# A change to a kernel

A Trainium2 kernel in raw Bass. Each change is traced through the code before it is run; then its result is given, and at the end why.

## The inputs

The reference program's inputs, by name, type and shape:

~~~text
x: float32 [32, 256, 512]
ctx_512: float32 [32, 256, 256]
L0_xattn_Wq: float32 [512, 512]
L0_xattn_bq: float32 [512]
L0_xattn_Wk: float32 [256, 512]
L0_xattn_bk: float32 [512]
L0_xattn_Wv: float32 [256, 512]
L0_xattn_bv: float32 [512]
L0_xattn_gamma: float32 [512]
L0_xattn_beta: float32 [512]
L1_xattn_Wq: float32 [512, 512]
L1_xattn_bq: float32 [512]
L1_xattn_Wk: float32 [256, 512]
L1_xattn_bk: float32 [512]
L1_xattn_Wv: float32 [256, 512]
L1_xattn_bv: float32 [512]
L1_xattn_Wo: float32 [512, 512]
L1_xattn_bo: float32 [512]
~~~

## The kernel

This version passes the check below. Parts that the changes do not touch are left out, as marked.

~~~python
from contextlib import ExitStack
import concourse.bass as bass
from concourse import mybir
F32 = mybir.dt.float32
F32R = mybir.dt.float32r
ALU = mybir.AluOpType
ACT = mybir.ActivationFunctionType
AX_X = mybir.AxisListType.X
P = 128
BANKS = 8
LOWEST = -3.4028235e38
EPS = 1e-6
FRONT = {"xT", "cT", "rb", "y", "s0", "rs", "wc", "pr"}
def tiles(name, n):
    return [(name, k) for k in range(n)]
STEADY = (tiles("xT", 4) + tiles("cT", 2) + tiles("y", 2) + tiles("nT", 4) + tiles("rb", 1) + tiles("s0", 2)
          + tiles("y1", 2) + [("wc", 0), ("rs", 0), ("wc", 1)] + tiles("s1", 2) + tiles("pr", 2) + tiles("pt", 2)
          + [("pr", 2), ("pc", 0), ("pr", 3), ("pc", 1)] + tiles("out", 4))
PREP0 = tiles("wqT0", 4) + tiles("wkT0", 2) + tiles("wqk0", 2) + tiles("u0", 1)
PREP1A = tiles("wqT1", 4) + tiles("wkT1", 2)
PREP1B = tiles("wvT1", 2) + tiles("wqk1", 2) + tiles("q1", 1)
PREP1C = [("u1", 0), ("wvo", 0), ("bo1", 0), ("wvo", 1)]
PREP_BANKS = (7, 0, 1, 2, 3, 4, 5, 6, 7) + (0, 1, 2, 3, 4, 5) + (6, 7, 2, 3, 6) + (3, 6, 4, 7)
def place_banks():
    bank, turn = {}, 0
    for t in STEADY:
        if t[0] in ("rb", "rs"):
            bank[t] = (turn + (3 if t[0] == "rb" else 4)) % BANKS
        else:
            bank[t] = turn % BANKS
            turn += 1
    bank.update(zip(PREP0 + PREP1A + PREP1B + PREP1C, PREP_BANKS))
    return bank
BANK = place_banks()
def front_only(order):
    return [t for t in order if t[0] in FRONT]
def insert_after(order, tile, extra):
    at = order.index(tile) + 1
    return order[:at] + extra + order[at:]
FIRST = insert_after(insert_after(insert_after(front_only(STEADY), ("y", 1), PREP1A), ("s0", 1), PREP1B),
                     ("pr", 3), PREP1C)
FIRST = PREP0 + FIRST
LATE = (2, 3)
BANK["late", 2], BANK["late", 3] = 0, 1
BEFORE_LAST = [t for t in STEADY if t[0] != "out" or t[1] not in LATE]
LAST = insert_after([t for t in STEADY if t[0] not in FRONT], ("y1", 1), [("late", 2)])
LAST = insert_after(LAST, ("s1", 1), [("late", 3)])
class Iteration:
    def __init__(self, pairs, known, j=None):
        self.pairs, self.known, self.j = pairs, known, j
        self.front = j is not None or known < pairs
        self.back = j is not None or known > 0
        self.parity = known % 2
        self.before_last, self.last = j is None and known == pairs - 1, j is None and known == pairs
    def times(self, per, plus):
        return self.known * per + plus if self.j is None else self.j * (2 * per) + (self.known * per + plus)
    def loads(self):
        n = 16 * (self.known // 2 + 1)
        return n if self.j is None else self.j * 16 + n
    def next_loads(self):
        n = 16 * ((self.known + 1) // 2 + 1)
        return n if self.j is None else self.j * 16 + n
    @property
    def more(self):
        return self.j is not None or self.known < self.pairs - 1
    def fill(self, tile):
        b = BANK[tile]
        def upto(order, end):
            return sum(1 for t in order[:end] if BANK[t] == b)
        if self.j is None and self.known == 0:
            return upto(FIRST, FIRST.index(tile) + 1)
        first, steady = upto(FIRST, len(FIRST)), upto(STEADY, len(STEADY))
        if self.last:
            before = first + (self.known - 2) * steady + upto(BEFORE_LAST, len(BEFORE_LAST))
            return before + upto(LAST, LAST.index(tile) + 1)
        return self.times(steady, first - steady + upto(STEADY, STEADY.index(tile) + 1))
def two_cross_attentions(nc, x, ctx, wq0, bq0, wk0, bk0, wv0, bv0, gamma, beta,
                         wq1, bq1, wk1, bk1, wv1, bv1, wo1, bo1, out):
    S, T, D = x.shape
    M, C = ctx.shape[1:]
    PAIRS = S // 2
    KD, KC = D // P, C // P
    J = 2 * T // P
    RT, RM = T // P, M // P
    SCALE = float(D) ** -0.5
# ... lines 86 to 89 left out
    with ExitStack() as whole:
        def sb(name, shape, dt=F32, scope=whole):
            return scope.enter_context(nc.sbuf_tensor(name, shape, dt))
        def pair(name, shape, scope=whole):
            return sb(name + "_hi", shape, F32R, scope), sb(name + "_lo", shape, F32R, scope)
        def sem(name):
            return whole.enter_context(nc.semaphore(name))
        psum = [whole.enter_context(nc.psum_tensor(f"bank{b}", [P, 512], F32)) for b in range(BANKS)]
        ident = sb("ident", [P, P])
        ones_r = sb("ones_r", [P, P], F32R)
        WQK = [pair("wqk0", [P, KD, C]), pair("wqk1", [P, KD, C])]
        WV0 = pair("wv0", [P, KC, D])
        WVO = pair("wvo", [P, KC, D])
# ... lines 103 to 105 left out
        bv0_rows = sb("bv0_rows", [P, D], F32R)
# ... lines 107 to 110 left out
        XN = [sb("x_even", [P, J, D]), sb("x_odd", [P, J, D])]
# ... lines 112 to 114 left out
        XT = pair("xT", [P, KD, J * P])
        Y = pair("y", [P, KC, J * P])
        E0 = sb("e0", [P, 2, RM, T])
        N = sb("n", [P, J, D])
# ... lines 119 to 123 left out
        RB = sb("rb", [P, J * P])
# ... lines 125 to 140 left out
        W = pair("w", [P, 2, RM, T])
        WC = pair("wc", [P, 2, KC, T])
        CT, CN = [CT_even, CT_odd], [CN_even, CN_odd]
# ... lines 144 to 159 left out
        NT = pair("nT", [P, KD, J * P])
        Y1 = pair("y1", [P, KC, J * P])
        PT = pair("pt", [P, 2, RM, T])
        PC = pair("pc", [P, 2, KC, T])
        E1 = sb("e1", [P, 2, RT, M])
        R = sb("r", [P, J, D])
# ... lines 166 to 170 left out
        ROWS = 4
        rows_in_or_stored = sem("rows_in_or_stored")
        wq0_loaded = [sem(f"wq0_block{k}_loaded") for k in range(KD)]
        loaded = {n: sem(f"{n}_loaded") for n in
                  ("wk0", "wv0", "rows0", "rows1", "cols", "wq1", "wk1", "wv1", "wo1")}
        ident_ready, consts_ready, zeroed = sem("ident_ready"), sem("consts_ready"), sem("zeroed")
        wv0_hi, wv0_ready, gscale_ready = sem("wv0_rounded"), sem("wv0_ready"), sem("gscale_ready")
        dots_ready, u_ready, c_ready = sem("dots_ready"), sem("u_ready"), sem("c_ready")
# ... lines 179 to 185 left out
        bv0_ready = sem("bv0_rows_ready")
# ... lines 187 to 192 left out
        def at(tile):
            return psum[BANK[tile]]
        def wait_filled(eng, it, name, k=0):
            eng.wait_ge(filled[BANK[name, k]], it.fill((name, k)))
        def wait_emptied(eng, it, name, k=0):
            eng.wait_ge(emptied[BANK[name, k]], it.fill((name, k)))
        before_last = Iteration(PAIRS, PAIRS - 1)
        def residual_of(it):
            return XN[1 - before_last.parity] if it.last else R
        def run(eng, iteration):
            iteration(Iteration(PAIRS, 0))
            with eng.Fori(0, (PAIRS - 2) // 2) as j:
                iteration(Iteration(PAIRS, 1, j))
                iteration(Iteration(PAIRS, 2, j))
            iteration(Iteration(PAIRS, PAIRS - 1))
            iteration(Iteration(PAIRS, PAIRS))
        @block.sync
        def _(sp):
            def known_early(it, value):
                if it.j is not None:
                    sp.compute_val(value)
                return value
            def rows_of(t, start):
                return t[bass.ds(start, J * P), :].rearrange("(j p) d -> p j d", p=P)
            def by_partition(v):
                return v.rearrange("(k p) -> p k", p=P)
# ... lines 219 to 270 left out
        def _(pe):
            def begin(it, name, k=0):
                n = it.fill((name, k))
                if it.j is not None or n > 1:
                    pe.wait_ge(emptied[BANK[name, k]], n - 1)
                return at((name, k))
            def end(mm, name, k=0):
                mm.then_inc(filled[BANK[name, k]], 1)
            def passes(w, m):
                return ((w[0], m[0]), (w[0], m[1]), (w[1], m[0]))
            def product(dst, terms, last=True, first=True):
                for n, (w, m) in enumerate(terms):
                    mm = pe.matmul(dst, w, m, start=first and n == 0, stop=last and n == len(terms) - 1)
                return mm
            def transposes(it, name, k, blocks):
                dst = begin(it, name, k)
                for n, src in enumerate(blocks):
                    mm = pe.transpose(dst[:, n * P:(n + 1) * P], src, ident[:])
                end(mm, name, k)
# ... lines 290 to 302 left out
            def spread(it, name, columns):
                transposes(it, name, 0, [columns[:, k:k + 1].to_broadcast([P, P]) for k in range(KD)])
            def transpose_kv(it, name, w, arrived):
                pe.wait_ge(arrived, 16)
                for g in range(2):
                    transposes(it, name, g, [w[:, c, e * P:(e + 1) * P]
                                             for e in (2 * g, 2 * g + 1) for c in range(KC)])
            def warm_up():
                for _ in range(5):
                    pe.matmul(psum[0][:], ones_r[:], ones_r[:, 0:1].to_broadcast([P, 512]), start=True, stop=True)
# ... lines 313 to 325 left out
            def prepare1a(it):
                pe.wait_ge(loaded["wq1"], 16)
                for e in range(KD):
                    transposes(it, "wqT1", e, [wq1_sb[:, k, e * P:(e + 1) * P] for k in range(KD)])
                transpose_kv(it, "wkT1", wk1_sb, loaded["wk1"])
            def prepare1b(it):
                transpose_kv(it, "wvT1", wv1_sb, loaded["wv1"])
                weight_products(it, 1, wqT1, wkT1)
                pe.wait_ge(dots_ready, (KD + KC + 1) + KD)
                spread(it, "q1", betaq)
# ... lines 336 to 349 left out
            def transpose_inputs(it):
                xn = XN[it.parity]
                pe.wait_ge(x_loaded[it.parity], it.loads())
                for k in range(KD):
                    transposes(it, "xT", k, [xn[:, j, k * P:(k + 1) * P] for j in range(J)])
                pe.wait_ge(ctx_loaded, it.times(16, 16))
                for c in range(KC):
                    transposes(it, "cT", c, [ctxn[:, j, c * P:(c + 1) * P] for j in range(J)])
            def transpose_n(it):
                pe.wait_ge(n_ready, it.times(J, 0))
                for k in range(KD):
                    transposes(it, "nT", k, [N[:, j, k * P:(k + 1) * P] for j in range(J)])
            def project(it, name, source, wqk, src):
                dst = [begin(it, name, c) for c in range(KC)]
                for k in range(KD):
                    wait_emptied(pe, it, source, k)
                    for c in range(KC):
                        w = [h[:, k, c * P:(c + 1) * P] for h in wqk]
                        mm = product(dst[c][:], passes(w, [h[:, k, :] for h in src]),
                                     first=k == 0, last=k == KD - 1)
                        if k == KD - 1:
                            end(mm, name, c)
            def spread_r0(it):
                pe.wait_ge(r0s_ready, it.times(1, 1))
                spread(it, "rb", r0s)
# ... lines 375 to 396 left out
                    dst = begin(it, "s1", b)
                    for tt in range(RT):
                        t0 = b * T + tt * P
                        terms = []
                        for c in range(KC):
                            terms += passes([h[:, c, t0:t0 + P] for h in Y1],
                                            [h[:, c, b * M:(b + 1) * M] for h in ct])
                        mm = product(dst[:, tt * M:(tt + 1) * M], terms)
                    end(mm, "s1", b)
            def weigh(it, name, b, cn, probs):
                dst = begin(it, name, b)
                for ct in range(KC):
                    terms = []
                    for mt in range(RM):
                        terms += passes([h[:, b * RM + mt, ct * P:(ct + 1) * P] for h in cn],
                                        [h[:, b, mt, :] for h in probs])
                    mm = product(dst[:, ct * T:(ct + 1) * T], terms)
                end(mm, name, b)
            def weigh0(it, b):
                pe.wait_ge(w_lo, it.times(2 * RM, (b + 1) * RM))
                if b == 0:
                    pe.wait_ge(cn_lo, it.times(1, 1))
                weigh(it, "wc", b, CN[it.parity], W)
            def row_sums(it):
                pe.wait_ge(w_lo_added, it.times(1, 1))
                dst = begin(it, "rs")
                end(product(dst[:], [(ones_r[:], W[0][:, :, mt, :]) for mt in range(RM)] + [(ones_r[:], w_lo_sum)]),
                    "rs")
            def transpose_probs(it, b):
                wait_emptied(pe, it, "s1", b)
                transposes(it, "pt", b, [E1[:, b, tt, mt * P:(mt + 1) * P] for mt in range(RM) for tt in range(RT)])
            def apply(it, name, j, source, left, right, extra=()):
                b, tt = divmod(j, RT)
                if tt == 0:
                    wait_emptied(pe, before_last if name == "late" else it, source, b)
                dst = begin(it, name, j)
                terms = []
                for ct in range(KC):
                    terms += passes([h[:, b, ct, tt * P:(tt + 1) * P] for h in left], [h[:, ct, :] for h in right])
                end(product(dst[:], terms + list(extra)), name, j)
            def predict(it, j):
                apply(it, "pr", j, "wc", WC, WV0, extra=[(rs_cut[:, j * P:(j + 1) * P], bv0_rows[:])])
            def iteration(it):
                begin_it = it.j is None and it.known == 0
                if begin_it:
                    prepare0(it)
                if it.front:
                    transpose_inputs(it)
                    project(it, "y", "xT", WQK[0], XT)
                if begin_it:
                    prepare1a(it)
                if it.back:
                    transpose_n(it)
                if it.front:
                    spread_r0(it)
                    scores0(it)
                if begin_it:
                    prepare1b(it)
                if it.back:
                    project(it, "y1", "nT", WQK[1], NT)
                if it.last:
                    apply(it, "late", 2, "pc", PC, WVO)
                if it.front:
                    weigh0(it, 0)
                    row_sums(it)
                    weigh0(it, 1)
                if it.back:
                    scores1(it)
                if it.last:
                    apply(it, "late", 3, "pc", PC, WVO)
                if it.front:
                    if begin_it:
                        pe.wait_ge(wv0_ready, 1)
                        pe.wait_ge(bv0_ready, 4)
                    wait_emptied(pe, it, "rs")
                    predict(it, 0)
                    predict(it, 1)
                if it.back:
                    transpose_probs(it, 0)
                    transpose_probs(it, 1)
                for b in range(2):
                    if it.front:
                        predict(it, 2 + b)
                    if it.back:
                        wait_emptied(pe, it, "pt", b)
                        weigh(it, "pc", b, CN[1 - it.parity], PT)
                if begin_it:
                    prepare1c(it)
                if it.back:
                    for j in range(LATE[0] if it.before_last else J):
                        apply(it, "out", j, "pc", PC, WVO)
            pe.wait_ge(consts_ready, 1)
            warm_up()
            run(pe, iteration)
        @block.scalar
        def _(act):
            def round_bank(it, name, k, dst, bias=None):
                wait_filled(act, it, name, k)
                if bias is not None:
                    i = act.activation(dst, at((name, k))[:], ACT.Identity, bias=bias)
                else:
                    i = act.activation(dst, at((name, k))[:], ACT.Copy)
                i.then_inc(hi[name] if name in hi else prep_hi, 1)
            def copy_bank(it, name, k, dst):
                wait_filled(act, it, name, k)
                act.activation(dst, at((name, k))[:], ACT.Copy).then_inc(emptied[BANK[name, k]], 1)
            def two(t, g):
                return t[:, 2 * g:2 * g + 2, :].rearrange("p k c -> p (k c)")
            def round_weights(it, L, k, scale):
                g, h = divmod(k, 2)
                wait_filled(act, it, f"wqk{L}", g)
                act.activation(WQK[L][0][:, k, :], at((f"wqk{L}", g))[:, h * C:(h + 1) * C], ACT.Copy,
                               scale=scale).then_inc(prep_hi, 1)
            def prepare0(it):
                for e in (0, 2):
                    copy_bank(it, "wqT0", e, wqT0[:, e, :])
                copy_bank(it, "wkT0", 0, two(wkT0, 0))
                for k in range(KD):
                    round_weights(it, 0, k, SCALE)
                copy_bank(it, "u0", 0, u_b[0][:])
                act.wait_ge(c_ready, 1)
            def prepare1a(it):
                for e in range(KD):
                    copy_bank(it, "wqT1", e, wqT1[:, e, :])
                for g in range(2):
                    copy_bank(it, "wkT1", g, two(wkT1, g))
            def prepare1b(it):
                for g in range(2):
                    copy_bank(it, "wvT1", g, two(wvT1, g))
                act.wait_ge(gscale_ready, 1)
                for k in range(KD):
                    round_weights(it, 1, k, gscale[:, k:k + 1])
            def cut_v0(it):
                act.wait_ge(loaded["wv0"], 16)
                act.activation(WV0[0][:], wv0_sb[:], ACT.Copy).then_inc(wv0_hi, 1)
            def prepare1c(it):
                copy_bank(it, "u1", 0, u_b[1][:])
                act.wait_ge(c_ready, 2)
                for c in range(KC):
                    round_bank(it, "wvo", c, WVO[0][:, c, :])
            def softmax0(it):
                for b in range(2):
                    act.wait_ge(neg0_ready, it.times(2, b + 1))
                    for mt in range(RM):
                        q = b * RM + mt
                        if mt == RM - 1:
                            wait_emptied(act, it, "s0", b)
                        e = act.activation(E0[:, b, mt, :], E0[:, b, mt, :], ACT.Exp, scale=-1.0,
                                           bias=neg0[:, q:q + 1], accum_out=sum0[:, q:q + 1])
                    e.then_inc(exp0_ready, 1)
                for b in range(2):
                    act.wait_ge(rinv0_ready, it.times(2, b + 1))
                    for mt in range(RM):
                        q = b * RM + mt
                        act.activation(W[0][:, b, mt, :], E0[:, b, mt, :], ACT.Copy,
                                       scale=rinv0[:, q:q + 1]).then_inc(hi["w"], 1)
            def softmax1(it):
                for b in range(2):
                    for tt in range(RT):
                        q = b * RT + tt
                        act.wait_ge(neg1_ready, it.times(J, q + 1 - J))
                        e = act.activation(E1[:, b, tt, :], at(("s1", b))[:, tt * M:(tt + 1) * M], ACT.Exp,
                                           bias=neg1[:, q:q + 1], accum_out=sum1[:, q:q + 1])
                    e.then_inc(emptied[BANK["s1", b]], 1)
            def place_bv0():
                act.wait_ge(rows_in_or_stored, 16 * ROWS)
                act.activation(rs_cut[:], bv0_b[:], ACT.Copy).then_inc(hi["rs"], 1)
                act.wait_ge(consts_ready, 3)
                for row in (0, 2 * P // 4):
                    act.activation(bv0_rows[row:row + 1, :], bv0_b[row:row + 1, :], ACT.Copy).then_inc(bv0_ready, 1)
            def row_terms(it, blocks):
                for j in blocks:
                    act.wait_ge(prod_ready, it.times(J, j + 1 - J))
                    act.activation(prod[j % 2][:], prod[j % 2][:], ACT.Copy,
                                   accum_out=r1[:, j:j + 1]).then_inc(r1_ready, 1)
            def shifted_row_terms(it):
                act.wait_ge(r1_ready, it.times(J, 0))
                act.activation(r1s[:], r1[:], ACT.Identity, bias=ccol[1][:, KC:KC + 1]).then_inc(r1s_ready, 1)
            def next_row_terms0(it):
                for j in range(J):
                    act.wait_ge(xprod_ready, it.times(J, j + 1))
                    act.activation(xprod[:, j, :], xprod[:, j, :], ACT.Copy,
                                   accum_out=r0[:, j:j + 1]).then_inc(r0_ready, 1)
                act.wait_ge(r0_ready, it.times(J, 2 * J))
                act.activation(r0s[:], r0[:], ACT.Identity, bias=ccol[0][:, KC:KC + 1]).then_inc(r0s_ready, 1)
            def halves(t, b):
                return t[:, b].rearrange("p k t -> p (k t)")
            def iteration(it):
                begin_it = it.j is None and it.known == 0
                if begin_it:
                    prepare0(it)
                if it.front:
                    for k in range(KD):
                        round_bank(it, "xT", k, XT[0][:, k, :])
                    for c in range(KC):
                        round_bank(it, "cT", c, CT[it.parity][0][:, c, :])
                    act.wait_ge(ctx_loaded, it.times(16, 16))
                    act.activation(CN[it.parity][0][:], ctxn[:], ACT.Copy).then_inc(hi["cn"], 1)
                    if begin_it:
                        cut_v0(it)
                        place_bv0()
                if it.back:
                    row_terms(it, (0, 1))
                if it.front:
                    for c in range(KC):
                        round_bank(it, "y", c, Y[0][:, c, :], bias=ccol[0][:, c:c + 1])
                if begin_it:
                    prepare1a(it)
                if it.back:
                    for k in range(KD):
                        round_bank(it, "nT", k, NT[0][:, k, :])
                if it.front:
                    copy_bank(it, "rb", 0, RB[:])
                if it.back:
                    row_terms(it, (2, 3))
                    shifted_row_terms(it)
                if it.front:
                    softmax0(it)
                if begin_it:
                    prepare1b(it)
                if it.back:
                    for c in range(KC):
                        round_bank(it, "y1", c, Y1[0][:, c, :], bias=ccol[1][:, c:c + 1])
                if it.front:
                    round_bank(it, "wc", 0, halves(WC[0], 0))
                    if begin_it:
                        act.wait_ge(bv0_ready, 4)
                    round_bank(it, "rs", 0, rs_cut[:])
                    round_bank(it, "wc", 1, halves(WC[0], 1))
                if it.back:
                    softmax1(it)
                if begin_it:
                    prepare1c(it)
                if it.back:
                    for b in range(2):
                        round_bank(it, "pt", b, halves(PT[0], b))
                    for b in range(2):
                        round_bank(it, "pc", b, halves(PC[0], b))
                if it.more:
                    next_row_terms0(it)
            run(act, iteration)
        @block.vector
        def _(dve):
            counted = {"prep": 0, "dots": 0}
            def low(it, name, k, dst, high, bias=None, per=0, back=0):
                dve.wait_ge(hi[name], it.times(per, k + 1 - back * per))
                src = at((name, k))[:]
                if bias is not None:
                    i = dve.scalar_tensor_tensor(dst, src, bias, high.bitcast(F32), ALU.add, ALU.subtract)
                else:
                    i = dve.tensor_tensor(dst, src, high.bitcast(F32), ALU.subtract)
                i.then_inc(emptied[BANK[name, k]], 1)
            def low_weights(it, name, k, parts, bank_parts, scales):
                counted["prep"] += len(parts)
                dve.wait_ge(prep_hi, counted["prep"])
                for (high, lo), src, scale in zip(parts, bank_parts, scales):
                    i = dve.scalar_tensor_tensor(lo, src, scale, high.bitcast(F32), ALU.mult, ALU.subtract)
                i.then_inc(emptied[BANK[name, k]], 1)
            def low_wqk(it, L, scale_of):
                for g in range(KD // 2):
                    bank = at((f"wqk{L}", g))
                    low_weights(it, f"wqk{L}", g, [[h[:, 2 * g + n, :] for h in WQK[L]] for n in range(2)],
                                [bank[:, n * C:(n + 1) * C] for n in range(2)],
                                [scale_of(2 * g + n) for n in range(2)])
            def dot(dst, a, b):
                n = counted["dots"]
                counted["dots"] += 1
                if n >= J:
                    dve.wait_ge(dots_ready, n - J + 1)
                i = dve.tensor_tensor_reduce(N[:, n % J, :], a, b, 1.0, 0.0, ALU.mult, ALU.add, dst)
                i.then_inc(dots_ready, 1)
            def dots_done():
                dve.wait_ge(dots_ready, counted["dots"])
            def wq_bk(L, wq, bk):
                for k in range(KD):
                    dot(dots[L][:, k:k + 1], wq[:, k, :], bk[:])
            def wk_bq(L, wk, bq, bk):
                for c in range(KC):
                    dot(dots[L][:, KD + c:KD + c + 1], wk[:, c, :], bq[:])
                dot(dots[L][:, KD + KC:], bk[:], bq[:])
                dots_done()
                dve.tensor_scalar(ccol[L], dots[L][:, KD:], SCALE, None, ALU.mult).then_inc(c_ready, 1)
            def prepare0(it):
                for e in (1, 3):
                    wait_filled(dve, it, "wqT0", e)
                    dve.tensor_copy(wqT0[:, e, :], at(("wqT0", e))[:]).then_inc(emptied[BANK["wqT0", e]], 1)
                wait_filled(dve, it, "wkT0", 1)
                dve.tensor_copy(wkT0[:, 2:4, :].rearrange("p k c -> p (k c)"), at(("wkT0", 1))[:])\
                   .then_inc(emptied[BANK["wkT0", 1]], 1)
                dve.wait_ge(loaded["rows0"], 16 * 2)
                dve.wait_ge(loaded["wk0"], 16)
                wk_bq(0, wk0_sb, bq0_b, bk0_b)
                for k in range(KD):
                    dve.wait_ge(wq0_loaded[k], 16)
                wq_bk(0, wq0_sb, bk0_b)
                dots_done()
                dve.tensor_scalar(terms[0][:, :KD], dots[0][:, :KD], SCALE, None, ALU.mult).then_inc(u_ready, 1)
                low_wqk(it, 0, lambda k: SCALE)
            def prepare1a(it):
                dve.wait_ge(loaded["cols"], 16 * 2)
                dve.tensor_scalar(gscale[:], gamma_col[:], SCALE, None, ALU.mult).then_inc(gscale_ready, 1)
                dve.wait_ge(rows_in_or_stored, 16 * ROWS)
                dve.tensor_tensor(bo1_b[:], bo1_b[:], beta_b[:], ALU.add).then_inc(beta_added, 1)
            def cut_v0(it):
                dve.wait_ge(wv0_hi, 1)
                dve.tensor_tensor(WV0[1][:], wv0_sb[:], WV0[0][:].bitcast(F32), ALU.subtract).then_inc(wv0_ready, 1)
                dve.wait_ge(hi["rs"], 1)
                for row in (P // 4, 3 * P // 4):
                    dve.tensor_tensor(bv0_rows[row:row + 1, :], bv0_b[row:row + 1, :],
                                      rs_cut[row:row + 1, :].bitcast(F32), ALU.subtract).then_inc(bv0_ready, 1)
            def row_terms1(it):
                dve.wait_ge(loaded["wq1"], 16)
                dve.wait_ge(loaded["rows1"], 16 * 2)
                wq_bk(1, wq1_sb, bk1_b)
                dots_done()
                dve.wait_ge(gscale_ready, 1)
                dve.tensor_tensor(terms[1][:, :KD], dots[1][:, :KD], gscale[:], ALU.mult).then_inc(u_ready, 1)
                wait_filled(dve, it, "q1")
                dve.tensor_tensor(bq1_b[:], at(("q1", 0))[:], bq1_b[:], ALU.add).then_inc(emptied[BANK["q1", 0]], 1)
            def beta_wq1(it):
                dve.wait_ge(rows_in_or_stored, 16 * ROWS)
                for e in range(KD):
                    wait_emptied(dve, it, "wqT1", e)
                    dot(betaq[:, e:e + 1], wqT1[:, e, :], beta_b[:])
                dots_done()
            def prepare1b(it):
                low_wqk(it, 1, lambda k: gscale[:, k:k + 1])
            def column_terms1(it):
                wait_emptied(dve, it, "q1")
                dve.wait_ge(loaded["wk1"], 16)
                wk_bq(1, wk1_sb, bq1_b, bk1_b)
            def finish_beta(it):
                dve.wait_ge(beta_added, 1)
                wait_filled(dve, it, "bo1")
                dve.tensor_tensor(beta_b[:], at(("bo1", 0))[:], bo1_b[:], ALU.add)\
                   .then_inc(emptied[BANK["bo1", 0]], 1)
            def prepare1c(it):
                for c in range(KC):
                    low_weights(it, "wvo", c, [[h[:, c, :] for h in WVO]], [at(("wvo", c))[:]], [1.0])
            def first_row_terms0():
                dve.wait_ge(x_loaded[0], 16)
                wait_emptied(dve, Iteration(PAIRS, 0), "u0")
                for j in range(J):
                    if j:
                        dve.wait_ge(r0_ready, j)
                    dve.tensor_tensor_reduce(RB[:], XN[0][:, j, :], u_b[0][:], 1.0, 0.0, ALU.mult,
                                             ALU.add, r0[:, j:j + 1]).then_inc(r0_ready, 1)
                dve.wait_ge(r0_ready, J)
                dve.tensor_scalar(r0s[:], r0[:], ccol[0][:, KC:KC + 1], None, ALU.add).then_inc(r0s_ready, 1)
            def maxima0(it):
                for b in range(2):
                    if b == 0:
                        wait_emptied(dve, it, "rb")
                    wait_filled(dve, it, "s0", b)
                    dve.memset(waited[:, b:b + 1], 0.0)
                    for mt in range(RM):
                        q = b * RM + mt
                        i = dve.tensor_tensor_reduce(E0[:, b, mt, :], at(("s0", b))[:, mt * T:(mt + 1) * T],
                                                     RB[:, b * T:(b + 1) * T], -1.0, -LOWEST, ALU.add, ALU.min,
                                                     neg0[:, q:q + 1])
                        i.then_inc(*((emptied[BANK["s0", b]], 1) if mt == RM - 1 else (neg0_ready, 1)))
            def maxima1(it):
                dve.wait_ge(r1s_ready, it.times(1, 0))
                for b in range(2):
                    wait_filled(dve, it, "s1", b)
                    q = slice(b * RT, (b + 1) * RT)
                    dve.tensor_reduce(negmx1[:, q], at(("s1", b))[:].rearrange("p (t m) -> p t m", t=RT), AX_X,
                                      ALU.max, negate=True).then_inc(negmx1_ready, 1)
                    dve.wait_ge(negmx1_ready, it.times(2, b - 1))
                    for q in range(b * RT, (b + 1) * RT):
                        dve.tensor_scalar(neg1[:, q:q + 1], negmx1[:, q:q + 1], r1s[:, q:q + 1], r1s[:, q:q + 1],
                                          ALU.subtract, ALU.add).then_inc(neg1_ready, 1)
            def normalise0(it):
                for b in range(2):
                    dve.wait_ge(exp0_ready, it.times(2, b + 1))
                    q = slice(b * RM, (b + 1) * RM)
                    dve.reciprocal(rinv0[:, q], sum0[:, q]).then_inc(rinv0_ready, 1)
                for b in range(2):
                    for mt in range(RM):
                        q = b * RM + mt
                        dve.wait_ge(hi["w"], it.times(2 * RM, q + 1))
                        dve.scalar_tensor_tensor(W[1][:, b, mt, :], E0[:, b, mt, :], rinv0[:, q:q + 1],
                                                 W[0][:, b, mt, :].bitcast(F32), ALU.mult, ALU.subtract)\
                           .then_inc(w_lo, 1)
            def output(it, j, name="out", pair_of=None):
                wait_filled(dve, it, name, j)
                dve.wait_ge(resid_ready, (pair_of or it).times(J, j + 1 - J))
                r = residual_of(pair_of or it)
                dve.scalar_tensor_tensor(r[:, j, :], at((name, j))[:], rinv1[:, j:j + 1], r[:, j, :],
                                         ALU.mult, ALU.add).then_inc(emptied[BANK[name, j]], 1)
            def norm_and_output(it):
                xn = XN[it.parity]
                def add(j):
                    wait_filled(dve, it, "pr", j)
                    dve.tensor_tensor(xn[:, j, :], at(("pr", j))[:], xn[:, j, :], ALU.add)\
                       .then_inc(emptied[BANK["pr", j]], 1)
                def statistics(j):
                    wait_emptied(dve, it, "pr", j)
                    dve.bn_stats(stats[:, j, :], xn[:, j, :]).then_inc(stats_ready, 1)
                def aggregate(b):
                    for j in range(b * RT, (b + 1) * RT):
                        dve.bn_aggr(mv[:, j, :], stats[:, j, :]).then_inc(mv_ready, 1)
                    dve.wait_ge(mv_ready, it.times(J, (b + 1) * RT))
                    q = slice(b * RT, (b + 1) * RT)
                    dve.tensor_scalar(var_eps[:, q], mv[:, q, 1], EPS, None, ALU.add).then_inc(var_ready, 1)
                def normalise(j):
                    dve.wait_ge(rstd_ready, it.times(2, j // RT + 1))
                    dve.tensor_scalar(N[:, j, :], xn[:, j, :], mv[:, j, 0:1], rstd[:, j:j + 1], ALU.subtract,
                                      ALU.mult).then_inc(n_ready, 1)
                def cut_pc(b):
                    low(it, "pc", b, halves(PC[1], b), halves(PC[0], b), per=2, back=1)
                def cut_pt(b):
                    low(it, "pt", b, halves(PT[1], b), halves(PT[0], b), per=2, back=1)
                if it.front:
                    add(0)
                    statistics(0)
                    add(1)
                if it.back:
                    cut_pt(0)
                    cut_pt(1)
                if it.front:
                    statistics(1)
                if it.back:
                    wait_emptied(dve, it, "s1", 1)
                    if it.last:
                        wait_emptied(dve, it, "late", 3)
                    dve.reciprocal(rinv1[:], sum1[:]).then_inc(rinv1_ready, 1)
                if it.front:
                    dve.wait_ge(stats_ready, it.times(J, RT))
                    add(2)
                    aggregate(0)
                    statistics(2)
                if it.back:
                    cut_pc(0)
                if it.front:
                    if it.back:
                        wait_filled(dve, it, "nT", KD - 1)
                        dve.wait_ge(scaled_ready, it.times(J, 0))
                    normalise(0)
                    normalise(1)
                    add(3)
                    statistics(3)
                if it.before_last:
                    dve.wait_ge(stats_ready, it.times(J, J))
                    aggregate(1)
                if it.back:
                    cut_pc(1)
                if it.before_last:
                    normalise(2)
                    normalise(3)
                if it.back:
                    dve.wait_ge(rinv1_ready, it.times(1, 0))
                    output(it, 0)
                    if it.front and not it.before_last:
                        dve.wait_ge(stats_ready, it.times(J, J))
                    output(it, 1)
                if it.front and not it.before_last:
                    if not it.back:
                        dve.wait_ge(stats_ready, it.times(J, J))
                    aggregate(1)
                    if not it.back:
                        finish_beta(it)
                if it.back and not it.before_last:
                    output(it, 2)
                if it.front and not it.before_last:
                    normalise(2)
                    normalise(3)
                if it.back and not it.before_last:
                    output(it, 3)
            def halves(t, b):
                return t[:, b].rearrange("p k t -> p (k t)")
            def iteration(it):
                begin_it = it.j is None and it.known == 0
                if begin_it:
                    prepare0(it)
                if it.front:
                    for k in range(KD):
                        low(it, "xT", k, XT[1][:, k, :], XT[0][:, k, :], per=KD)
                    for c in range(KC):
                        low(it, "cT", c, CT[it.parity][1][:, c, :], CT[it.parity][0][:, c, :], per=KC)
                    if begin_it:
                        first_row_terms0()
                    for c in range(KC):
                        low(it, "y", c, Y[1][:, c, :], Y[0][:, c, :], bias=ccol[0][:, c:c + 1], per=KC)
                if begin_it:
                    prepare1a(it)
                    cut_v0(it)
                if it.back:
                    for k in range(KD):
                        low(it, "nT", k, NT[1][:, k, :], NT[0][:, k, :], per=KD, back=1)
                if it.front:
                    maxima0(it)
                if begin_it:
                    beta_wq1(it)
                if it.front:
                    normalise0(it)
                if begin_it:
                    row_terms1(it)
                if it.back:
                    for c in range(KC):
                        low(it, "y1", c, Y1[1][:, c, :], Y1[0][:, c, :], bias=ccol[1][:, c:c + 1], per=KC, back=1)
                if it.front:
                    low(it, "wc", 0, halves(WC[1], 0), halves(WC[0], 0), per=2)
                    dve.wait_ge(hi["rs"], it.times(1, 2))
                    dve.tensor_tensor(rs_cut[P // 2:, :], at(("rs", 0))[P // 2:, :],
                                      rs_cut[P // 2:, :].bitcast(F32), ALU.subtract)\
                        .then_inc(emptied[BANK["rs", 0]], 1)
                    low(it, "wc", 1, halves(WC[1], 1), halves(WC[0], 1), per=2)
# ... lines 905 to 918 left out
        def _(pool):
            pool.memset(ones_r[:].bitcast(F32), 1.0).then_inc(consts_ready, 1)
            pool.memset(ident[:], 0.0).then_inc(ident_ready, 1)
            pool.wait_ge(ident_ready, 1)
            pool.affine_select(out=ident[:], in_=ident[:], compare_op=ALU.not_equal, fill=1.0, base=0,
                               pattern=[[-1, P]], channel_multiplier=1).then_inc(ident_ready, 1)
            pool.memset(minus_half[:], -0.5).then_inc(consts_ready, 1)
            pool.memset(bv0_rows[:].bitcast(F32), 0.0).then_inc(consts_ready, 1)
            pool.wait_ge(consts_ready, 2)
            def cut_ctx(it):
                pool.wait_ge(hi["cn"], it.times(1, 1))
                pool.tensor_tensor(CN[it.parity][1][:], ctxn[:], CN[it.parity][0][:].bitcast(F32), ALU.subtract)\
                    .then_inc(cn_lo, 1)
            def bv_wo():
                pool.wait_ge(loaded["wo1"], 16)
                pool.wait_ge(loaded["cols"], 16 * 2)
                pool.wait_ge(u_ready, 2)
                pool.tensor_tensor(wq1_sb[:], wo1_sb[:], bv1_col[:].unsqueeze(2).to_broadcast([P, KD, D]), ALU.mult)\
                    .then_inc(bvwo_ready, 1)
                for half in (2, 1):
                    pool.wait_ge(bvwo_ready, 3 - half)
                    pool.tensor_tensor(wq1_sb[:, 0:half, :], wq1_sb[:, 0:half, :], wq1_sb[:, half:2 * half, :],
                                       ALU.add).then_inc(bvwo_ready, 1)
            def rstds(it):
                for b in range(2):
                    pool.wait_ge(var_ready, it.times(2, b + 1))
                    q = slice(b * RT, (b + 1) * RT)
                    pool.tensor_tensor(rstd[:, q], var_eps[:, q], minus_half[:, q], ALU.pow).then_inc(rstd_ready, 1)
            def row_products(it, blocks):
                for j in blocks:
                    pool.wait_ge(n_ready, it.times(J, j + 1 - J))
                    if j >= 2:
                        pool.wait_ge(r1_ready, it.times(J, j - 1 - J))
                    pool.tensor_tensor(prod[j % 2][:], N[:, j, :], u_b[1][:], ALU.mult).then_inc(prod_ready, 1)
            def next_column_products(it):
                if it.j is None and it.known == 0:
                    wait_emptied(pool, it, "u0")
                wait_filled(pool, it, "y", KC - 1)
                pool.wait_ge(x_loaded[1 - it.parity], it.next_loads())
                for j in range(J):
                    pool.tensor_tensor(xprod[:, j, :], XN[1 - it.parity][:, j, :], u_b[0][:], ALU.mult)\
                        .then_inc(xprod_ready, 1)
            def add_w_lo(it):
                pool.wait_ge(w_lo, it.times(2 * RM, 2 * RM))
                pool.tensor_tensor(w_lo_sum.rearrange("p (b t) -> p b t", b=2), W[1][:, :, 0, :].bitcast(F32),
                                   W[1][:, :, 1, :].bitcast(F32), ALU.add).then_inc(w_lo_added, 1)
            def scale_n(it):
                if not it.last:
                    pool.wait_ge(rows_in_or_stored, it.times(16, 16 * (ROWS - 1)))
                r = residual_of(it)
                for j in range(J):
                    pool.wait_ge(n_ready, it.times(J, j + 1 - J))
                    pool.tensor_tensor(r[:, j, :], N[:, j, :], gamma_b[:], ALU.mult).then_inc(scaled_ready, 1)
            def add_beta(it, blocks):
                r = residual_of(it)
                for j in blocks:
                    pool.wait_ge(scaled_ready, it.times(J, j + 1 - J))
                    pool.tensor_tensor(r[:, j, :], r[:, j, :], beta_b[:], ALU.add).then_inc(resid_ready, 1)
# ... lines 977 to 996 left out
            def guarded(it):
                if it.j is None and it.known == 0:
                    iteration(it)
                    wait_emptied(pool, it, "u1")
                    wait_emptied(pool, it, "bo1")
                else:
                    iteration(it)
            run(pool, guarded)
_INS = ['x', 'ctx_512', 'L0_xattn_Wq', 'L0_xattn_bq', 'L0_xattn_Wk', 'L0_xattn_bk', 'L0_xattn_Wv', 'L0_xattn_bv',
        'L0_xattn_gamma', 'L0_xattn_beta', 'L1_xattn_Wq', 'L1_xattn_bq', 'L1_xattn_Wk', 'L1_xattn_bk',
        'L1_xattn_Wv', 'L1_xattn_bv', 'L1_xattn_Wo', 'L1_xattn_bo']
def kernel(**inputs):
# ... lines 1009 to 1014 left out
    for name in _INS:
        a = _np.ascontiguousarray(inputs[name])
        arrays[f"in_{name}_dram"] = a
        args.append(nc.dram_tensor(f"in_{name}_dram", a.shape, _mybir.dt.from_np(a.dtype), kind="ExternalInput").ap())
    args.append(nc.dram_tensor("out_0_dram", inputs['x'].shape, _mybir.dt.float32, kind="ExternalOutput").ap())
# ... lines 1020 to 1023 left out
~~~

## The check

Each version is built for the chip and then run in the instruction-level simulator with its race detector on. The run must end, and the outputs must be finite and agree with the reference within bounds. A version can fail by a data race, a semaphore race, a deadlock, NaN or inf, wrong values, a read of memory that it has not written, or a refusal by the build. The simulator fills memory that was never written with NaN and refuses most reads of bytes that still belong to an earlier tile.

## Change 1, to the kernel above

~~~diff
--- before.py
+++ after.py
@@ -594,7 +594,6 @@
                     act.activation(CN[it.parity][0][:], ctxn[:], ACT.Copy).then_inc(hi["cn"], 1)
                     if begin_it:
                         cut_v0(it)
-                        place_bv0()
                 if it.back:
                     row_terms(it, (0, 1))
                 if it.front:
@@ -602,6 +601,7 @@
                         round_bank(it, "y", c, Y[0][:, c, :], bias=ccol[0][:, c:c + 1])
                 if begin_it:
                     prepare1a(it)
+                    place_bv0()
                 if it.back:
                     for k in range(KD):
                         round_bank(it, "nT", k, NT[0][:, k, :])
~~~

### Trace

1. Hunk one removes `place_bv0()` from ACT's first iteration, where it stood after `cut_v0(it)` and before the `y` rounds. Hunk two calls it after ACT's `prepare1a(it)`, before the `rb` copy. Touched: `rs_cut`, `bv0_b`, `bv0_rows` rows 0 and 64, semaphores `hi["rs"]`, `bv0_ready`, and the waits on `rows_in_or_stored` (64) and `consts_ready` (3). No bank, shape or index changes.

2. Does the move close a cycle? DVE's `cut_v0` does `dve.wait_ge(hi["rs"], 1)`, so DVE now waits for ACT's `prepare1a`, which waits for PE's `wqT1` (banks 0 to 3) and `wkT1` (banks 4, 5). PE's `begin` for these needs the earlier tiles of those banks emptied: `xT` 0..3 on banks 0..3 and `cT` 0, 1 on 4, 5. Both are emptied by DVE's `low` calls, which precede `cut_v0`. PE also waits on `loaded["wq1"]` and `loaded["wk1"]`; the SP lines are left out. DVE's `maxima0` already waited for `rb`, which PE fills after its `prepare1a`, so most of this dependency existed before. The printed lines show no cycle.

3. Do the semaphore counts still work? `hi["rs"]` gets 1 from `place_bv0` and 2 from `round_bank(it, "rs", 0, ...)`, both on ACT and in that order still. DVE waits for 1, later for 2. `bv0_ready` gets two increments from ACT and two from DVE; ACT waits for 4 before overwriting `rs_cut`, and PE waits for 4 before reading `bv0_rows`. These waits hold. For `rows_in_or_stored` at 64, stores come only after outputs that need ACT's later work, so the value is still met by the row loads.

4. Are `rs_cut` and `bv0_b` safe at the later time? DVE reads both in `cut_v0` after low `y`, as before, so their contents had to survive to that point already. DVE's later `maxima0` begins with `wait_emptied(dve, it, "rb")`, and ACT's `rb` copy follows `place_bv0`. ACT's reads therefore precede that DVE work. No conflict appears here.

5. Who initialises `bv0_rows`, and which writers must follow it? Pool runs `pool.memset(bv0_rows[:].bitcast(F32), 0.0).then_inc(consts_ready, 1)`, the third `consts_ready` increment, over all 128 partitions. ACT writes rows 0 and 64 after `act.wait_ge(consts_ready, 3)`, so ACT is ordered.

6. DVE writes rows 32 and 96 (`for row in (P // 4, 3 * P // 4)`). Its waits in `cut_v0` are `wv0_hi` at 1 and `hi["rs"]` at 1; neither is `consts_ready`. Does `hi["rs"]` imply the memset? In `place_bv0` the order is: wait 64, activation on `rs_cut` with the `hi["rs"]` increment, then `act.wait_ge(consts_ready, 3)`. The increment comes before the wait, so it carries no knowledge of the memset.

7. What ordered DVE before the change? ACT's `y` rounds came after `place_bv0`, hence after the wait for 3. DVE's `low(it, "y", ...)` waits for `hi["y"]` at 1 and 2, before `cut_v0`. That chain was memset, `consts_ready` 3, ACT, `hi["y"]`, DVE. After the change the `y` rounds precede the wait for 3, and so do the `prepare1a` copies. The chain is gone.

8. Is there another chain? PE's printed wait is `consts_ready` at 1, which the `ones_r` memset can supply. Ident readiness comes from `affine_select`, issued before the `bv0_rows` memset. PE's `cn_lo` wait is in `weigh0`, later than everything DVE has observed at `cut_v0`; `bvwo_ready` comes from `bv_wo`, which needs `u_ready` 2, which DVE raises only in `row_terms1`, after `cut_v0`. DVE's waits on `loaded`, `dots_ready` and `filled` give no edge from the `bv0_rows` memset in printed code. SP's lines, PE's `prepare0` and part of the DVE tail are left out and are not assumed to supply one.

9. Does time alone separate them? The Trainium skill states that engines run in parallel and synchronise only through semaphores, and that unsynchronised access to the same memory is a hazard. The early memset probably lands first, so values would probably be right, but two engines write partitions 32 and 96 with no ordering edge.

10. Weighed: counts, banks and deadlock paths close. The fault is the Pool memset of `bv0_rows` against DVE's writes of rows 32 and 96, unordered on every schedule by the printed waits. The forecast is a data race. The remaining doubt is an unseen wait that restores the edge.

Verdict before the run: it fails with a data race (chance of passing: 17 in 100).

### Result

The version failed with a data race.

~~~text
RaceCondition: Single-core race (core 0)
WRITE(bv0_rows) without proper synchronization with prior op WRITE(bv0_rows) which is Pool instruction #10, but this WRITE is only synchronized with Pool instructions through #8.
Prior Instruction I-2843 :  PL Memset out=[dt.float32@bv0_rows_set:[[512, 128], [1, 512]]] mode=Const constant=0  update:S[consts_ready]++1
Current Instruction I-2222 : DVE TensorTensor wait:S[rs_hi_ready]>=1 out=[dt.float32r@bv0_rows_set+16384:[[512, 1], [1, 512]]] in=[dt.float32@bv0_b_set+16384:[[512, 1], [1, 512]], dt.float32@rs_cut_set+16384:[[512, 1], [1, 512]]] op=AluOpType.subtract  update:S[bv0_rows_ready]++1
~~~

## Trying a fix

Steps 6 and 7 found this fault. The prior op, Pool instruction #10, is the `bv0_rows` memset; the DVE write at offset 16384, row 32, waits only for `rs_hi_ready` and knows Pool through #8. DVE needs its own wait for the third `consts_ready` increment, which also covers row 96.

~~~diff
--- before.py
+++ after.py
@@ -702,4 +702,5 @@
                 dve.tensor_tensor(WV0[1][:], wv0_sb[:], WV0[0][:].bitcast(F32), ALU.subtract).then_inc(wv0_ready, 1)
                 dve.wait_ge(hi["rs"], 1)
+                dve.wait_ge(consts_ready, 3)
                 for row in (P // 4, 3 * P // 4):
                     dve.tensor_tensor(bv0_rows[row:row + 1, :], bv0_b[row:row + 1, :],
~~~

The third `consts_ready` increment belongs to the `bv0_rows` memset, so both DVE row writes now follow it. Pool issues that memset near its start and behind no wait on DVE or ACT, so the added wait should close no cycle, and it changes no count. The moved call remains. The remaining risk is a second ordering that the old place of `place_bv0()` supplied, perhaps for memory shared in left-out lines; that seems small. Chance of passing: 90 in 100.

The patched version passed the check.

The run confirms that the count of 3 is reached and that no second ordering fault shows; the patched version was not run on a chip. The patch cures the fault and keeps the move. It gives up no legal overlap. Putting ACT's `act.wait_ge(consts_ready, 3)` before the `rs_cut` activation would also serve, untested.

## Why change 1 failed

The rule that decides the case is that a semaphore carries only what its poster had waited for or done before posting. The Trainium skill's architecture page says that engines meet only through semaphores and that unsynchronised access to the same memory is a real hazard.

Before the change ACT's `y` rounds followed `place_bv0`, and DVE's `low` for `y` waited for `hi["y"]` ahead of `cut_v0`.

On a chip a late memset would zero the low parts of the bias in those rows; the early memset makes this improbable in time but nothing excludes it (not run).

The trace in hindsight. The forecast was right. Steps 6 and 7 decided it, and they hold. Step 2's remark on `loaded` and step 3's claim about stores rest partly on SP lines left out. Step 8 left open an unseen wait from omitted code; the message settles that no such edge reaches DVE before its write of row 32. The message names row 32 alone, but row 96 is written by the same loop behind the same waits, and the wait in the patched version stands before both.

To carry over. When a block holding a wait is moved later on one engine, list every increment that used to follow that wait and check which other engines relied on them for ordering. A semaphore posted before the wait inside the same block does not carry it.
